# A change to a kernel

A Trainium2 kernel in raw Bass. Each change is traced through the code before it is run; then its result is given, and at the end why.

## The inputs

From the reference program:

~~~python
kernel_name = 'mk_adaln_attn_ffn_d2_seqx_r8_00ec2e'
~~~

The reference program's inputs, by name, type and shape:

~~~text
x: float32 [4, 256, 256]
fside_BxSxS_0: float32 [4, 256, 256]
cond_512: float32 [4, 64]
L0_cond_w: float32 [256]
L0_cond_u: float32 [256]
L0_attn_Wq: float32 [256, 256]
L0_attn_bq: float32 [256]
L0_attn_Wk: float32 [256, 256]
L0_attn_bk: float32 [256]
L0_attn_Wv: float32 [256, 256]
L0_attn_bv: float32 [256]
L0_attn_Wo: float32 [256, 256]
L0_attn_bo: float32 [256]
L0_cond2_w: float32 [256]
L0_cond2_u: float32 [256]
L0_ffn_W1: float32 [1024, 256]
L0_ffn_b1: float32 [1024]
L0_ffn_W2: float32 [256, 1024]
L0_ffn_b2: float32 [256]
L1_cond_w: float32 [256]
L1_cond_u: float32 [256]
L1_attn_Wq: float32 [256, 256]
L1_attn_Wk: float32 [256, 256]
L1_attn_Wv: float32 [256, 256]
L1_attn_Wb: float32 [256, 16]
L1_attn_bb: float32 [16]
L1_attn_Wo: float32 [256, 256]
L1_cond2_w: float32 [256]
L1_cond2_u: float32 [256]
L1_ffn_wg: float32 [256, 8]
L1_ffn_fc1_w: float32 [8, 256, 1024]
L1_ffn_fc1_b: float32 [8, 1024]
L1_ffn_fc2_w: float32 [8, 1024, 256]
L1_ffn_fc2_b: float32 [8, 256]
~~~

## The kernel

This version passes the check below. Parts that the changes do not touch are left out, as marked.

~~~python
from contextlib import ExitStack
import numpy as np
import concourse.bass as bass
from concourse import mybir
F32 = mybir.dt.float32
F32R = mybir.dt.float32r
BF16 = mybir.dt.bfloat16
I32 = mybir.dt.int32
ALU = mybir.AluOpType
ACT = mybir.ActivationFunctionType
AX = mybir.AxisListType
P = 128
B, T, D = 4, 256, 256
N = B * T
CT = D // P
H = 16
HD = D // H
HALF = HD // 2
QT = T // P
VW = HD + 1
NW = 2
NV = 3
GH = 4
NG = H // GH
NGS = (H // GH, 3 * H // GH)
HID = 1024
MT = HID // P
E = 8
CAP = 2 * N // E
TD = 64
NT = N // P
BLK = 32
NB = P // BLK
NS = T // BLK
HQ = 4
Q4 = H // HQ
QP = Q4 // 2
KG = 9
KP = 8
NK = 3
VB = Q4 * HD + Q4
RUNS_Q = ((0, 1), (0, 2), (1, 3), (0, 1))
RUNS_K = ((0, 2), (0, 2), (0, 1), (2, 3))
SROWS = sum(hi - lo for lo, hi in RUNS_Q) * HD
MROWS = SROWS + 2
MASKED = -1e30
NO_KEY = 1e20
TWO_BF16_ONES = float(np.array([0x3F803F80], np.uint32).view(np.float32)[0])
EXP30 = float(np.exp(np.float32(30.0)))
ROUND = 12582912.0
QMAX = 7.0
THRESHOLD = 0.05
SCORE_SCALE = 1.0 / HD ** 0.5
PRODUCTS = ((0, 0), (0, 1), (1, 0))
RINGS = {
    ("proj", 0): ("big", ("act", "dve")), ("proj", 1): ("mid", ("dve",)), ("vproj", None): ("mid", ("act", "dve")),
    ("scores", 0): ("big", ("dve",)), ("scores", 1): ("mid", ("dve",)),
    ("probs", 0): ("big", ("act",)), ("probs", 1): ("mid", ("act",)),
    ("kscores", None): ("mid", ("act",)), ("kdiag", None): ("mid", ("act",)), ("kprobs", None): ("mid", ("act",)),
    ("pv", 0): ("big", ("act",)), ("pv", 1): ("mid", ("act",)),
    ("otr", 0): ("big", ("dve",)), ("otr", 1): ("mid", ("dve",)),
    ("oT", 0): ("big", ("act",)), ("oT", 1): ("mid", ("act",)),
    ("wo", 0): ("big", ("dve",)), ("wo", 1): ("mid", ("dve",)),
    ("fc1", None): ("big", ("act",)), ("fc2", None): ("big", ("act",)),
    ("count", None): ("mid", ("act",)), ("ytok", None): ("mid", ("act",)), ("xtok", None): ("mid", ("act",)), ("dispT", None): ("small", ("dve",)),
    ("up", None): ("duo", ("dve",)), ("down", None): ("rest", ("dve",)),
    ("max", None): ("small", ("act",)), ("kmax", None): ("small", ("act",)),
    ("solve", None): ("small", ("dve",)),
    ("route", None): ("mid", ("dve",)), ("rank", None): ("small", ("dve",)),
    ("slots", None): ("small", ("dve",)), ("gates", None): ("small", ("dve",)),
}
BANKS = {"big": ((0, 1, 2), (3, 4, 5)), "mid": ((0,), (1,), (2,), (3,)), "small": ((6,), (7,)),
         "duo": ((0, 1), (3, 4)), "rest": ((2,), (5,))}
def ring_of(step):
    if (step[0], None) in RINGS:
        return RINGS[step[0], None]
    return RINGS.get((step[0], step[1] if len(step) > 1 else None))
def group_blocks(g):
    return (7,) if g < 2 else ((0, 6), (1, 5), (2, 4))[g // 2 - 1] if g < 8 else (3,)
def group_heads(g):
    return (0, Q4) if g == 8 else (g % 2 * QP, g % 2 * QP + QP)
def later_blocks(g):
    return ((0,), (1, 6), (2, 5), (3, 4))[g // 2]
def score_heads(j):
    t, r = divmod(j, 3)
    return (4 * t, 4 * t + 4) if r == 2 else (4 * t + 2 * r, 4 * t + 2 * r + 2)
def spread(chain, ahead):
    o = []
    for i, unit in enumerate(chain):
        o += [unit] + ahead[i * len(ahead) // len(chain):(i + 1) * len(ahead) // len(chain)]
    return o
def first_layer():
    units = [(0, 2), (1, 0), (0, 3), (1, 1), (2, 0), (2, 1), (1, 2), (3, 0), (2, 2), (1, 3), (3, 1), (2, 3), (3, 2), (3, 3)]
    stream = [("wkv", *units[0])]
    for i, unit in enumerate(units):
        stream += [("wkv", *units[i + 1])] if i + 1 < len(units) else []
        stream += [("back", *unit), ("weigh", *unit)]
    stream = iter(stream)
    order, vector = [], []
    def both(*steps):
        order.extend(steps)
        vector.extend(steps)
    def others(*steps):
        order.extend(steps)
    def vec(*steps):
        vector.extend(steps)
    def recur(n=1):
        for _ in range(n):
            step = next(stream)
            both(step)
            if step[0] == "wkv":
                both(("scale", *step[1:]))
    both(("keys", 0), ("values", 0), ("wkv", 0, 0), ("scale", 0, 0), ("keys", 1), ("back", 0, 0), ("weigh", 0, 0), ("gate", 0, 0))
    both(("values", 1), ("wkv", 0, 1), ("scale", 0, 1), ("back", 0, 1))
    others(("proj", 0, 0))
    vec(("proj", 0, 0))
    both(("largest", 0), ("split", 0, 0), ("weigh", 0, 1), ("gate", 0, 1), ("keys", 2), ("keys", 3), ("values", 2))
    recur(1)
    others(("proj", 0, 1))
    both(("values", 3), ("largest", 1))
    vec(("proj", 0, 1))
    both(("scores", 0, 0, 0), ("limit", 0), ("limit", 1))
    recur(1)
    both(("scores", 0, 0, 1), ("split", 0, 1), ("scores", 0, 0, 2))
    recur(1)
    both(("scores", 0, 0, 3), ("minus", 0, 0), ("max", 0, 0), ("ternary", 0))
    recur(1)
    for b in range(B):
        nxt, third, last = b + 1 < B, b + 2 < B, b - 1
        if third:
            both(("gate", 0, b + 2))
        both(("probs", 0, b, 0))
        if nxt:
            both(("scores", 0, b + 1, 0))
        if b:
            both(("oT", 0, last))
        recur()
        both(("probs", 0, b, 1))
        if nxt:
            both(("scores", 0, b + 1, 1))
        if third:
            others(("proj", 0, b + 2))
        if b:
            others(("wo", 0, last))
        recur()
        if third:
            vec(("proj", 0, b + 2))
        if b:
            vec(("wo", 0, last))
            both(("gate", 1, last))
        else:
            both(("ternary", 1))
        both(("probs", 0, b, 2))
        if nxt:
            both(("scores", 0, b + 1, 2))
        recur()
        both(("probs", 0, b, 3))
        if nxt:
            both(("scores", 0, b + 1, 3), ("minus", 0, b + 1))
        if b:
            others(("fc1", last, 0), ("fc1", last, 1))
        if nxt:
            others(("max", 0, b + 1))
        if third:
            both(("split", 0, b + 2))
        recur()
        recur()
        both(("pv", 0, b))
        if b == 0:
            both(("alpha", 0), ("alpha", 1))
        recur()
        if b:
            others(("fc2", last))
        others(("otr", 0, b))
        recur()
        if b:
            vec(("fc2", last))
        vec(("otr", 0, b))
        if b < B - 1:
            recur()
    last = B - 1
    both(("oT", 0, last))
    recur(2)
    both(("wo", 0, last), ("gate", 1, last))
    others(("fc1", last, 0), ("fc1", last, 1), ("fc2", last))
    for step in stream:
        both(step)
        if step[0] == "wkv":
            both(("scale", *step[1:]))
    vec(("fc2", last))
    both(("quant",))
    return order, vector
def make_order():
    def groups(kind, layer, b):
        n = {"kscores": KG, "kprobs": KP}.get(kind, NGS[layer])
        return [(kind, layer, b, j) for j in range(n)]
    o = first_layer()[0]
    def vproj(b):
        return [("vproj", b, 0), ("vproj", b, 1)]
    def pv(b):
        return [("pv", 1, b, 0), ("pv", 1, b, 1)]
    def otr(b):
        return [[("otr", 1, b, 0)], [("otr", 1, b, 1)]]
    def keys_then_queries(b):
        return [("proj", 1, b, 1), ("split", 1, b, 1), ("proj", 1, b, 0), ("split", 1, b, 0)]
    o += [("requant", 0), ("gate", 2, 0)] + keys_then_queries(0) + [("qload", 0)] + vproj(0) + [("requant", 1), ("gate", 2, 1)]
    o += keys_then_queries(1) + [("qload", 1)] + vproj(1) + [("requant", 2), ("requant", 3), ("gate", 2, 2)]
    o += groups("kscores", 1, 0) + [("kmax", 1, 0)] + groups("scores", 1, 0)[:6] + [("kdiag", 0, 0), ("kdiag", 0, 1), ("den", 0), ("blocks", 0)]
    o += groups("kprobs", 1, 0) + groups("scores", 1, 0)[6:] + [("minus", 1, 0), ("max", 1, 0)]
    o += groups("kscores", 1, 1) + [("kmax", 1, 1)] + keys_then_queries(2)
    o += [("kdiag", 1, 0), ("kdiag", 1, 1), ("den", 1), ("blocks", 1)] + groups("kprobs", 1, 1) + groups("probs", 1, 0) + [("qload", 2)] + vproj(2)
    def one_each(steps):
        return [[step] for step in steps]
    def queries(b):
        return one_each(groups("scores", 1, b)) + [[("minus", 1, b), ("max", 1, b)]]
    def out(b):
        return [[("oT", 1, b)], [("wo", 1, b), ("gate", 3, b)]]
    p1, p2, p3 = (one_each(groups("probs", 1, b)) for b in range(1, B))
    def inverted(b):
        return one_each(groups("kscores", 1, b)) + [[("kmax", 1, b)]], [[("kdiag", b, 0)], [("kdiag", b, 1), ("den", b), ("blocks", b)]]
    (k2, d2), (k3, d3) = inverted(2), inverted(3)
    ahead = [k2 + [[("gate", 2, 3)], [("proj", 1, 3, 1), ("split", 1, 3, 1)]] + d2 + [[("proj", 1, 3, 0), ("split", 1, 3, 0)]] + one_each(vproj(3))
             + queries(1),
             k3 + otr(0) + d3 + p1[:4] + [[("oT", 1, 0)]] + p1[4:8] + out(0)[1:] + p1[8:] + [[("qload", 3)]] + queries(2),
             otr(1) + p2[:4] + [[("oT", 1, 1)]] + p2[4:8] + out(1)[1:] + p2[8:]
             + queries(3),
             otr(2) + p3[:4] + [[("oT", 1, 2)]] + p3[4:8] + out(2)[1:] + p3[8:]]
    for b in range(B):
        solve = [[("inverse", b), ("solve", b, 0, 0), ("solve", b, 0, 1)]]
        for s in range(1, NS):
            solve += [[(kind, b, s - (kind == "update"), half) for half in range(2)] for kind in ("update", "solve")]
        o += sum(spread(solve, ahead[b]), [])
        if b + 2 < B:
            o += groups("kprobs", 1, b + 2)[:6]
        else:
            o += [("route", i) for i in range(B - 1) if b == B - 1] + [("count",)] * (b == B - 1)
        o += pv(b)
        if b + 2 < B:
            o += groups("kprobs", 1, b + 2)[6:]
    last = sum(out(B - 1), [])
    o += [("wfirst", 0, 0), ("otr", 1, B - 1, 0), ("otr", 1, B - 1, 1), ("wsplit", 0, 0), last[0], ("wfirst", 0, 1)] + last[1:]
    o += [("wfirst", 1, 0), ("wsplit", 0, 1), ("route", B - 1)] + [("ytok", i) for i in range(B)] + [("xtok", i) for i in range(B)]
    o += [("wfirst", 1, 1), ("choice", 0), ("choice", 1), ("rank", 0), ("rank", 1), ("onehot", 0), ("slots", 0), ("gather", 0)]
    o += [("wsplit", 1, 0), ("weights",), ("dispT", 0), ("gates", 0), ("up", 0, 0), ("onehot", 1), ("onehot", 2), ("slots", 1), ("gather", 1)]
    o += [("slots", 2), ("gather", 2), ("hsplit", 0, 0), ("up", 0, 1), ("wsplit", 1, 1), ("dispT", 1), ("onehot", 3), ("slots", 3)]
    for e in range(E - 2):
        o += [("hsplit", e, 1), ("wsplit", e + 2, 0), ("up", e + 1, 0), ("dispT", e + 2)]
        more = [("gather", e + 3)] if e + 3 < E else []
        o += more + [("hsplit", e + 1, 0), ("down", e, 0), ("down", e, 1)] + [("onehot", n) for n in range(e + 4, min(E, e + 5))]
        o += [("wsplit", e + 2, 1), ("up", e + 1, 1)] + [("slots", n) for n in range(e + 4, min(E, e + 5))]
    o += [("hsplit", E - 2, 1), ("up", E - 1, 0), ("hsplit", E - 1, 0), ("down", E - 2, 0), ("down", E - 2, 1), ("up", E - 1, 1),
          ("hsplit", E - 1, 1), ("down", E - 1, 0), ("down", E - 1, 1)]
    return o
ORDER = make_order()
def lag(order):
    o, held, solving = [], [], False
    for step in order:
        if step[0] == "den":
            o += held
            held = []
        chain = step[0] in ("inverse", "update", "solve", "den", "blocks")
        if step[0] == "inverse":
            solving = True
        if solving and not chain:
            if step[0:2] == ("gate", 2):
                o.append(step)
                continue
            if step[0] == "minus" or step[0] == "kscores" and step[3] == KG - 1:
                o += held + [step]
                held = []
                continue
# ... lines 272 to 279 left out
        if step[0] in ("update", "solve") and step[-1] == 1 or not solving:
# ... lines 281 to 283 left out
DVE_ORDER = lag(first_layer()[1] + ORDER[len(first_layer()[0]):])
assert all([s for s in DVE_ORDER if s[0] == k] == [s for s in ORDER if s[0] == k]
           for k in ("wkv", "weigh", "gate", "minus", "split"))
assert [s for s in DVE_ORDER if ring_of(s) and ring_of(s)[0] == "big" and "dve" in ring_of(s)[1]] == \
    [s for s in ORDER if ring_of(s) and ring_of(s)[0] == "big" and "dve" in ring_of(s)[1]]
def count_rings():
    seen = {r: 0 for r in BANKS}
    freed = {(r, s, e): 0 for r in BANKS for s in range(len(BANKS[r])) for e in ("act", "dve")}
    last = {}
    out = {}
    for step in ORDER:
# ... lines 295 to 298 left out
        n = seen[ring]
        slot = n % len(BANKS[ring])
        before = {}
        for bank in BANKS[ring][slot]:
            before.update(last.get(bank, {}))
        seen[ring] += 1
        after = {}
# ... lines 306 to 312 left out
USE = count_rings()
NUMBER = {}
for _step in ORDER:
    NUMBER[_step] = sum(1 for s in NUMBER if s[0] == _step[0])
CONSTS = {"ident": P, "tri": P, "ones": P, "cos": T, "sin": CT * T, "masks": 4 * P, "rev": E,
          "trash": 2 * NT}
CONST_W = sum(CONSTS.values())
CONST_AT = {}
# ... lines 321 to 324 left out
COLS = {"w": 4 * CT, "u": 4 * CT, "bq": CT, "bk": CT, "bo": CT, "b1": MT, "b2": CT, "fb1": E * MT}
COL_W = sum(COLS.values())
COL_AT = {}
# ... lines 328 to 331 left out
PARTS_W = 2 * 2 * (CT * HID + MT * D + MT * CAP + CT * CAP)
def program(nc, d):
    with ExitStack() as ctx:
        def sem(name):
            return ctx.enter_context(nc.semaphore(name))
        words = (nc.sbuf_usable_end - nc.sbuf_base) // 4 - 16
        with nc.sbuf_tensor("arena", [P, words], F32) as arena:
            pass
        ctx.enter_context(nc.sbuf_tensor("below_parts", [P, words - PARTS_W], F32))
        psum = ctx.enter_context(nc.psum_tensor("psum", [P, 8, 512], F32))
        top = [0]
        def take(n, at=None):
            if at is None:
                at, top[0] = top[0], top[0] + n
                assert top[0] <= words, (top[0], words)
            return arena[:, at:at + n]
        def v3(ap, a):
            return ap.rearrange("p (a b) -> p a b", a=a)
# ... lines 350 to 356 left out
        QK, KQ, QK_STRICT, KQ_STRICT = range(4)
# ... lines 358 to 365 left out
        G = [v3(take(CT * N), CT) for _ in range(2)]
# ... lines 367 to 387 left out
        otok = v3(take(QT * D), QT)
        oT = v3(take(CT * T), CT)
        mnegs = {k: take(QT * H) for k in ("max", "kmax")}
        mparts = {k: take(QT * H).bitcast(BF16) for k in ("max", "kmax")}
        mT = [take(P // 2).bitcast(BF16) for _ in range(2)]
        rec = take(QT * H)
# ... lines 394 to 419 left out
        def oraw(layer, b):
            return v3(oraw0 if layer == 0 else invT[b % 2], 4)
# ... lines 422 to 436 left out
        def parts_of(name, rows, n):
            return [[ctx.enter_context(nc.sbuf_tensor(f"{name}_{which}_parts{i}", [P, rows, n], F32R))
                     for which in ("first", "second")] for i in range(2)]
# ... lines 440 to 442 left out
        w_parts = [fc1_parts, parts_of("fc2", MT, D)]
        rows_order = [s for s in ORDER if s[0] in ("max", "kmax")]
        tern_flat = take(CT * HID, at=r1 + 4 * (H * T // 2))
        oraw0 = take(QT * H * 32, at=r1 + 5 * (H * T // 2))
# ... lines 447 to 449 left out
        def tern_tmp(i):
            return v3(tern_flat, (CT, MT)[i])
        def tern_junk(i):
            return v3(prob_flat[:, i * CT * HID:(i + 1) * CT * HID], (CT, MT)[i])
        def tern_part(i, k):
            return small[:, 8 + 3 * i + k:9 + 3 * i + k]
        def limit(i, k):
            return small[:, 24 + 2 * i + k:25 + 2 * i + k]
        def x_count(g, b):
            return (g - 1) * B + b + 1
        def stack_of(name, layer, b):
            return b % (NK if layer and name == "k" else 2)
        def stack_count(name, layer, b):
            loads = [(l, i) for l in range(layer + 1) for i in range(B) if (l, i) <= (layer, b) and (l or name != "kq")
                     and stack_of(name, l, i) == stack_of(name, layer, b)]
            return 16 * len(RUNS_Q) * len(loads)
        def row_count(name, layer, b):
            n = b // 2 + 1
            if layer and name == "q":
                n += B // 2
            return 16 * n * (1 if name == "q" else HQ)
        R = {}
        rt_at = [0]
        def ra(n):
            rt_at[0] += n
            return rt[:, rt_at[0] - n:rt_at[0]]
# ... lines 476 to 489 left out
        def big(slot, bank):
            return psum[:, 3 * slot + bank, :]
        def wide(slot):
            return psum[:, 3 * slot:3 * slot + 2, :]
        def bank_of(slot):
            return psum[:, slot, :]
        def one(layer, slot):
            return bank_of(slot) if layer else wide(slot)[:, 0, :]
        def heads_of(layer, slot, j):
            if layer:
                first, last = score_heads(j)
                n = last - first
                return [(n == QP, first, last, bank_of(slot).rearrange("p (h t) -> p h t", h=n))]
            return [(True, j * GH, (j + 1) * GH, wide(slot).rearrange("p a (h t) -> p (a h) t", h=2)),
                    (False, j * GH, (j + 1) * GH, big(slot, 2).rearrange("p (h t) -> p h t", h=GH))]
        def block_cols(slot, heads, most, n):
            at = 0 if n == most else heads * most
            return bank_of(slot)[:, at:at + heads * n].rearrange("p (q n) -> p q n", q=heads)
        def score_cols(slot, g, s):
            first, last = group_heads(g)
            return block_cols(slot, last - first, (group_blocks(g)[-1] + 1) * BLK, (s + 1) * BLK)
        def later_cols(slot, g, s):
            return block_cols(slot, QP, T - (later_blocks(g)[0] + 1) * BLK, T - (s + 1) * BLK)
        def acc(half):
            return psum[:, 4 + half, :].rearrange("p (q i) -> p q i", q=QP)
        def single(slot):
            return psum[:, 6 + slot, :]
# ... lines 517 to 522 left out
        ones_ready = sem("ones_rows_ready")
# ... lines 524 to 536 left out
        parts_ready = [sem(f"{n}_parts_ready") for n in ("q", "k")]
# ... lines 538 to 574 left out
        HALVES = [slice(i * H // 2, (i + 1) * H // 2) for i in range(2)]
        def bt(b):
            return slice(b * T, (b + 1) * T)
        def wait_done(eng, step, by):
            ring, slot, n, before, after = USE[step]
            eng.wait_ge(freed[ring, slot, by], after[by])
        def wait_pe(eng, step):
            eng.wait_ge(written[USE[step][0]], USE[step][2] + 1)
        Z_PER_B = 2 * (NS - 1)
        def z_count(b, s, half):
            return Z_PER_B * b + 2 * (s - 1) + half + 1
        def upd_count(b, s, half):
            return Z_PER_B * b + 2 * s + half + 1
        @block.sync
        def _(sp):
# ... lines 590 to 603 left out
            def load_half(e, i):
                if e >= NW:
                    sp.wait_ge(w_second[i], e - NW + 1)
                sp.dma_start(fcw[e % NW][i], d[("fc1", "fc2")[i]][e]).then_inc(w_loaded[e % NW], 16)
            def load_expert(e):
                for i in range(2):
                    load_half(e, i)
            def load_stack(name, layer, b, i, runs):
                at = stack_of(name, layer, b)
                rows = d["parts"][layer * B + b, i].rearrange("a c (e h) t -> (a c e) h t", h=H)
                r = 0
                for lo, hi in runs:
                    sp.dma_start(stack[name, at][r:r + (hi - lo) * HD, :, :], rows[lo * HD:hi * HD, :, :]
                                 ).then_inc(stacked[name, at], 16)
                    r += (hi - lo) * HD
            for step in ORDER:
                kind = step[0]
                if kind == "split":
                    layer, b = step[1:3]
                    n = layer * B + b
                    of = step[3:] or (1, 0)
                    for o in of:
                        sp.wait_ge(parts_ready[o], n + 1)
                        sp.dma_start(d["parts"][n, 1 - o].rearrange("a c p t -> p a c t"),
                                     part[:, o].rearrange("p a (c t) -> p a c t", c=CT)).then_inc(parts_stored[o], 16)
                    if 1 in of:
                        sp.wait_ge(parts_stored[1], 16 * (n + 1))
                        if layer == 0 and b >= 2:
                            wait_pe(sp, ("probs", 0, b - 2, NGS[0] - 1))
                        elif layer == 1:
                            wait_pe(sp, ("probs", 0, b + 2, NGS[0] - 1) if b < 2 else ("probs", 1, max(0, b - NK), NGS[1] - 1)
                                    if b >= NK else ("fc2", B - 1))
                        load_stack("k", layer, b, 0, RUNS_K)
                        if layer:
# ... lines 638 to 641 left out
                            elif b >= 2:
                                wait_pe(sp, ("kprobs", 1, b - 2, KP - 1))
                            load_stack("kq", layer, b, 0, RUNS_Q)
                    if layer == 0:
                        sp.wait_ge(parts_stored[0], 16 * (n + 1))
                        load_stack("q", layer, b, 1, RUNS_Q)
                elif kind == "qload":
                    b = step[1]
                    sp.wait_ge(parts_stored[0], 16 * (B + b + 1))
                    wait_pe(sp, ("probs", 0, b + 2, NGS[0] - 1) if b < 2 else ("probs", 1, b - 2, NGS[1] - 1))
                    load_stack("q", 1, b, 1, RUNS_Q)
                elif kind in ("max", "kmax"):
                    _, layer, b = step
                    name = "q" if kind == "max" else "kq"
# ... lines 656 to 678 left out
                elif kind == "pv" and step[1] == 1 and step[2] and step[3] == 0:
                    b = step[2]
                    wait_pe(sp, ("probs", 1, b, NGS[1] - 1))
                    if b == B - 1:
                        sp.wait_ge(w_loaded[0], 16)
                    for e, i in (((1, 1),), ((0, 0),), ((0, 1), (1, 0)))[b - 1]:
                        load_half(e, i)
                    if b == B - 1:
                        wait_pe(sp, ("vproj", B - 1, 1))
                        sp.dma_start(b2b, d["fb2"].rearrange("(o e) c -> o e c", o=1).to_broadcast([P, E, D])).then_inc(b2_loaded, 16)
                elif kind in ("ytok", "xtok"):
# ... lines 690 to 701 left out
        def _(pe):
            def acquire(step):
                ring, slot, n, before, after = USE[step]
                for key in before:
                    pe.wait_ge(freed[key], before[key])
                return slot
            def mm(out, lhsT, rhs, start=True, stop=True):
                return nc.tensor.matmul(out, lhsT, rhs, start=start, stop=stop)
            def wrote(step, ins):
                ins.then_inc(written[USE[step][0]], 1)
            count = {}
            for step in ORDER:
                kind = step[0]
                i = count.get(kind, 0)
                count[kind] = i + 1
                if kind == "proj":
                    layer, b = step[1:3]
                    g = 0 if layer == 0 else 2
                    pe.wait_ge(gated, NUMBER["gate", g, b] + 1)
                    if b == 0:
                        pe.wait_ge(loaded[f"att{layer}"], 16 * (5 if layer == 0 else 3))
# ... lines 723 to 731 left out
                        for t in range(QT):
                            for ci in range(CT):
                                tok = b * T + t * P
                                last = mm(big(slot, 2)[:, t * D:(t + 1) * D], y[:, ci, tok:tok + P], wv[:, ci, :],
                                          ci == 0, ci == CT - 1)
                    wrote(step, last)
                elif kind == "vproj":
                    _, b, a = step
                    if b == 0:
                        pe.wait_ge(loaded["wv1"], 32)
                    slot = acquire(step)
                    for s in range(a * NB, (a + 1) * NB):
                        for ci in range(CT):
                            tok = b * T + s * BLK
                            for hh in range(HQ):
                                out = bank_of(slot)[hh * BLK:(hh + 1) * BLK, (s % NB) * VB:(s % NB + 1) * VB]
                                last = mm(out, G[0][:, ci, tok:tok + BLK], wvb[:, ci, hh, :], ci == 0, ci == CT - 1)
                    wrote(step, last)
                elif kind == "kscores":
                    _, layer, b, g = step
                    if g == 0:
                        pe.wait_ge(stacked["kq", b % 2], stack_count("kq", layer, b))
                        pe.wait_ge(stacked["k", stack_of("k", layer, b)], stack_count("k", layer, b))
                    slot = acquire(step)
                    q_, k_ = stack["kq", b % 2], stack["k", stack_of("k", layer, b)]
                    mask = maskb[:, QK_STRICT, :]
                    blocks = group_blocks(g)
                    first, end = group_heads(g)
                    for s in blocks:
                        n = (s + 1) * BLK
                        for q in range(first, end):
                            for hh in range(HQ):
                                h = hh * Q4 + q
                                mm(score_cols(slot, g, s)[hh * BLK:(hh + 1) * BLK, q - first, :], q_[0:SROWS, h, s * BLK:(s + 1) * BLK],
                                   k_[0:SROWS, h, 0:n], s == blocks[0] and q == first, False)
                    for s in blocks:
                        n = (s + 1) * BLK
                        for hh in range(HQ):
                            rows = slice(hh * BLK, (hh + 1) * BLK)
                            last = mm(score_cols(slot, g, s)[rows, :, n - BLK:n], identb[:, rows],
                                      mask[:, rows].unsqueeze(1).to_broadcast([P, end - first, BLK]), False, s == blocks[-1])
                    wrote(step, last)
                elif kind == "kdiag":
                    _, b, a = step
                    pe.wait_ge(mrows["kq", b % 2], row_count("kq", 1, b))
                    if b == 0:
                        pe.wait_ge(ones_ready, NK)
                    slot = acquire(step)
                    q_, k_ = stack["kq", b % 2], stack["k", stack_of("k", 1, b)]
                    mask = maskb[:, KQ_STRICT, :]
                    for m in range(BLK // 2):
                        s, q = divmod(a * BLK // 2 + m, Q4)
                        for hh in range(HQ):
                            h = hh * Q4 + q
                            cols_ = slice(s * BLK, (s + 1) * BLK)
                            mm(bank_of(slot)[hh * BLK:(hh + 1) * BLK, m * BLK:(m + 1) * BLK], k_[0:MROWS, h, cols_],
                               q_[0:MROWS, h, cols_], m == 0, False)
                    for hh in range(HQ):
                        rows = slice(hh * BLK, (hh + 1) * BLK)
                        last = mm(bank_of(slot)[rows, :].rearrange("p (m i) -> p m i", i=BLK), identb[:, rows],
                                  mask[:, rows].unsqueeze(1).to_broadcast([P, BLK // 2, BLK]), False, True)
                    wrote(step, last)
                elif kind == "kprobs":
                    _, layer, b, g = step
                    slot = acquire(step)
                    q_, k_ = stack["kq", b % 2], stack["k", stack_of("k", layer, b)]
                    for s in later_blocks(g):
                        cols_ = later_cols(slot, g, s)
                        for q in range(g % 2 * QP, g % 2 * QP + QP):
                            for hh in range(HQ):
                                h = hh * Q4 + q
                                last = mm(cols_[hh * BLK:(hh + 1) * BLK, q % QP, :],
                                          k_[0:MROWS, h, s * BLK:(s + 1) * BLK], q_[0:MROWS, h, (s + 1) * BLK:T])
                    wrote(step, last)
                elif kind == "scores":
                    _, layer, b, j = step
                    par = b % 2
                    if j == 0:
                        pe.wait_ge(stacked["q", par], stack_count("q", layer, b))
                        pe.wait_ge(stacked["k", stack_of("k", layer, b)], stack_count("k", layer, b))
                        if i == 0:
                            pe.wait_ge(casts_ready, 4)
                    slot = acquire(step)
                    q_, k_ = stack["q", par], stack["k", stack_of("k", layer, b)]
                    mask = maskb[:, QK, :]
                    for late, first, end, out in heads_of(layer, slot, j):
                        rows, n = (slice(P, T), T) if late else (slice(0, P), P)
                        for h in range(first, end):
                            mm(out[:, h - first, :], q_[0:SROWS, h, rows], k_[0:SROWS, h, 0:n], layer == 0 or h == first, False)
                            if layer == 0:
                                last = mm(out[:, h - first, n - P:n], identb, mask, False, True)
                        if layer:
                            last = mm(out[:, :, n - P:n], identb, mask.unsqueeze(1).to_broadcast([P, end - first, P]), False, True)
                    wrote(step, last)
                elif kind in ("max", "kmax"):
                    n = rows_order.index(step)
                    pe.wait_ge(mparts_ready[kind], NUMBER[step] + 1)
                    slot = acquire(step)
                    out = single(slot)[:, 0:P // 2].bitcast(BF16)
                    wrote(step, nc.tensor.transpose(out[0:2 * QT * H, :], mparts[kind], identb))
                elif kind == "probs":
                    _, layer, b, j = step
                    par = b % 2
                    if j == 0:
                        pe.wait_ge(mrows["q", par], row_count("q", layer, b))
                        if b == 0:
                            pe.wait_ge(ones_ready, NK if layer else 2)
                    slot = acquire(step)
                    q_, k_ = stack["q", par], stack["k", stack_of("k", layer, b)]
# ... lines 841 to 850 left out
                elif kind == "pv":
                    layer, b = step[1:3]
                    wait_done(pe, ("probs", layer, b, NGS[layer] - 1), "act")
                    if layer == 0:
                        wait_done(pe, ("proj", 0, b), "dve")
                        val = vflat[b % NV]
                    else:
# ... lines 858 to 866 left out
                    wrote(step, last)
                elif kind == "otr":
                    layer, b = step[1:3]
                    wait_done(pe, ("pv", layer, b, 1) if layer else ("pv", 0, b), "act")
# ... lines 871 to 877 left out
                    wrote(step, last)
                elif kind == "oT":
                    _, layer, b = step
                    wait_done(pe, ("otr", 1, b, 1) if layer else ("otr", 0, b), "dve")
                    slot = acquire(step)
                    out = v3(one(layer, slot), CT)
# ... lines 884 to 888 left out
                elif kind == "wo":
                    _, layer, b = step
                    wait_done(pe, ("oT", layer, b), "act")
                    slot = acquire(step)
                    out = v3(one(layer, slot), CT)
                    for co in range(CT):
                        for ci in range(CT):
                            last = mm(out[:, co, :], wo[:, ci, co * P:(co + 1) * P], oT[:, ci, :],
                                      ci == 0, ci == CT - 1)
                    wrote(step, last)
                elif kind == "fc1":
                    _, b, half = step
                    if i == 0:
                        pe.wait_ge(tern_ready, 2)
                    pe.wait_ge(gated, NUMBER["gate", 1, b] + 1)
                    slot = acquire(step)
                    out = wide(slot).rearrange("p a (m t) -> p (a m) t", m=2)
# ... lines 906 to 920 left out
                elif kind == "update":
                    _, b, s, half = step
                    wait_done(pe, ("solve", b, s, half), "dve")
                    if s == 0:
                        wait_done(pe, ("kprobs", 1, b, KP - 1), "act")
                        if b == 0:
                            pe.wait_ge(pad_ready, 1)
# ... lines 928 to 935 left out
                elif kind == "solve":
                    _, b, s, half = step
                    if s == 0:
                        pe.wait_ge(invT_ready, b + 1)
                        wait_done(pe, ("vproj", b, 1), "act")
                    else:
                        pe.wait_ge(z_ready, z_count(b, s, half))
# ... lines 943 to 951 left out
                elif kind == "route":
                    b = step[1]
                    pe.wait_ge(gated, NUMBER["gate", 3, b] + 1)
                    pe.wait_ge(loaded["att1"], 16 * 4)
                    slot = acquire(step)
# ... lines 957 to 979 left out
                    def earlier(out, rows):
                        mm(out, trib, rows, True, False)
                        for t in range(NT - 1):
                            last = mm(out[:, t + 1:], onesb, rows[:, t:t + 1].to_broadcast([P, NT - 1 - t, E]), False, t == NT - 2)
                        return last
# ... lines 985 to 1049 left out
        def _(act):
            own = [0]
            def step_(ins):
                own[0] += 1
                ins.then_inc(act_own, 1)
            def settle():
                act.wait_ge(act_own, own[0])
            def filled(step):
                wait_pe(act, step)
                return USE[step][1]
            def give_back(step, ins):
                ins.then_inc(freed[USE[step][0], USE[step][1], "act"], 1)
            A = nc.scalar.activation
# ... lines 1063 to 1066 left out
            for step in ORDER:
# ... lines 1068 to 1109 left out
                elif kind == "proj" and step[1] == 0:
# ... lines 1111 to 1113 left out
                    if n:
                        for o in range(2):
                            act.wait_ge(parts_ready[o], n)
                            act.wait_ge(parts_stored[o], 16 * n)
                    for o, bias in ((0, col["bq"]), (1, col["bk"])):
# ... lines 1119 to 1187 left out
                elif kind == "pv":
                    layer, b = step[1:3]
                    slot = filled(step)
                    if layer == 0:
                        if b:
                            wait_pe(act, ("otr", 0, b - 1))
                    else:
                        wait_pe(act, ("solve", b, NS - 1, 1))
# ... lines 1196 to 1236 left out
                elif kind == "fc2":
                    b = step[1]
                    slot = filled(step)
                    if b:
                        wait_pe(act, ("pv", 0, b) if b < B - 1 else ("oT", 0, b))
                    for c in range(CT):
                        ins = A(ffn[b][:, c, :], big(slot, 0)[:, c * T:(c + 1) * T], ACT.Identity,
# ... lines 1244 to 1292 left out
        def _(dve):
            V = nc.vector
            own = [0]
            def st(ins):
                own[0] += 1
                ins.then_inc(dve_own, 1)
            def settle():
                dve.wait_ge(dve_own, own[0])
            def link(ins):
                st(ins)
                settle()
            def filled(step):
                wait_pe(dve, step)
                return USE[step][1]
            def give_back(step, ins):
                ins.then_inc(freed[USE[step][0], USE[step][1], "dve"], 1)
            def after_give_back(step):
                wait_done(dve, step, "dve")
            def r3(name, s=None):
                return v3(R[name] if s is None else R[name][s], NT)
            def e8(ap):
                return ap.unsqueeze(2).to_broadcast([P, NT, E])
# ... lines 1315 to 1330 left out
            for step in DVE_ORDER:
# ... lines 1332 to 1363 left out
                elif kind == "weigh":
# ... lines 1365 to 1377 left out
                    if c == 2:
                        wait_pe(dve, ("proj", 0, b))
                    elif c == 3:
                        wait_pe(dve, ("fc1", b, 1))
# ... lines 1382 to 1411 left out
                elif kind == "split":
# ... lines 1413 to 1419 left out
                    else:
                        of, o = (1, 0), slice(0, 2)
                        wait_done(dve, ("proj", layer, b), "act")
                    link(V.tensor_tensor(qf[:, o], qf[:, o], part[:, o, 0], ALU.subtract))
                    link(V.tensor_copy(part[:, o, 1], qf[:, o]))
                    for i in of:
                        V.tensor_tensor(part[:, i, 2], qf[:, i], part[:, i, 1], ALU.subtract).then_inc(parts_ready[i], 1)
                    for i in of:
                        dve.wait_ge(parts_ready[i], n + 1)
                elif kind == "kscores":
                    _, layer, b, g = step
# ... lines 1431 to 1440 left out
                    if g == 0 and b:
                        wait_pe(dve, ("kmax", 1, b - 1))
                        wait_done(dve, ("kscores", layer, b - 1, KG - 1), "act")
                    link(V.tensor_scalar_min(hi, mneg[:, ss, qs], NO_KEY))
                    link(V.scalar_tensor_tensor(out=lo, in0=mneg[:, ss, qs], scalar=NO_KEY, in1=hi, op0=ALU.min,
                                                op1=ALU.subtract))
                    V.tensor_tensor(nbias.rearrange("p (s q) -> p s q", q=Q4)[:, ss, qs], hi, lo, ALU.add).then_inc(nbias_ready, 1)
                    if g == KG - 1:
                        dve.wait_ge(nbias_ready, NUMBER[step] + 1)
                        V.nop().then_inc(mparts_ready["kmax"], 1)
                elif kind == "scores":
                    _, layer, b, j = step
# ... lines 1453 to 1569 left out
                elif kind == "den":
                    b = step[1]
                    wait_done(dve, ("kscores", 1, b, KG - 1), "act")
                    link(V.tensor_scalar_max(ncc[b], ncc[b], 1e-20))
                    link(V.reciprocal(ncc[b], ncc[b]))
                    link(V.scalar_tensor_tensor(out=ncc[b], in0=ncc[b], scalar=-1.0, in1=beta[b % 2], op0=ALU.mult,
                                                op1=ALU.mult))
                elif kind == "blocks":
                    b = step[1]
                    if b >= 2:
                        dve.wait_ge(inv_ready, b - 1)
                    wait_done(dve, ("kdiag", b, 1), "act")
                    st(V.transpose(cTs[b % 2], ncc[b]))
                    st(V.transpose(blkAs[b % 2].rearrange("p (i j) -> p i j", i=BLK), diag.rearrange("p (n i) -> p i n", i=BLK)))
                    settle()
                    V.nop().then_inc(blocks_ready, 1)
                elif kind == "inverse":
                    b = step[1]
                    dve.wait_ge(inv_ready, b + 1)
                    if b >= 2:
                        wait_pe(dve, ("otr", 1, b - 2, 1))
                    V.transpose(invT[b % 2].rearrange("p (n i) -> p i n", i=BLK),
                                blkX.rearrange("p (i j) -> p i j", i=BLK)).then_inc(invT_ready, 1)
# ... lines 1593 to 1687 left out
                elif kind == "weights":
# ... lines 1689 to 1691 left out
                    for i in range(2):
                        st(V.tensor_tensor(R["gate"][i], R["m"][i], R["rec"], ALU.mult))
                    settle()
                    st(V.tensor_tensor(r3("t1"), r3("oh", 0), e8(R["gate"][0]), ALU.mult))
                    link(V.tensor_tensor(r3("free"), r3("oh", 1), e8(R["gate"][1]), ALU.mult))
                    link(V.tensor_tensor(R["t1"], R["t1"], R["free"], ALU.add))
                    share, half = (R[k].rearrange("p (n s) -> p n s", s=2) for k in ("share", "half"))
# ... lines 1699 to 1743 left out
                elif kind == "down":
                    _, e, s = step
                    slot = filled(step)
                    dve.wait_ge(bias_ready, 2 * e + s + 1)
                    row = eo[e % 2][:, s, :]
                    settle()
                    ins = V.scalar_tensor_tensor(out=row, in0=big(slot, 2)[:, 0:D], scalar=slot_gate[:, 2 * e + s:2 * e + s + 1],
                                                 in1=row, op0=ALU.mult, op1=ALU.add)
                    give_back(step, ins)
        @block.gpsimd
        def _(pool):
            own = [0]
            def link(ins):
                own[0] += 1
                ins.then_inc(pool_own, 1)
                pool.wait_ge(pool_own, own[0])
            RED = bass.bass_isa.ReduceOp
            G_ = nc.gpsimd
            def ones_rows(par):
                two = stack["k", par][SROWS:MROWS, :, :].rearrange("p h t -> p (h t)").bitcast(F32)
                G_.memset(two, TWO_BF16_ONES).then_inc(ones_ready, 1)
                pool.wait_ge(ones_ready, par + 1)
            ones_rows(0)
            ones_rows(1)
            for flat in vflat + [uflat]:
                G_.memset(flat, 1.0).then_inc(aug_ready, 1)
            for step in ORDER:
                kind = step[0]
                if kind == "largest":
                    i = step[1]
                    pool.wait_ge(tern_in, i + 1)
                    G_.partition_all_reduce(small[:, 34 + i:35 + i], small[:, 32 + i:33 + i], P, RED.max
                                            ).then_inc(tern_max, 1)
                    pool.wait_ge(tern_max, i + 1)
                elif kind == "ternary":
                    i = step[1]
                    pool.wait_ge(tern_above, 2 * (i + 1))
                    pool.wait_ge(tern_abs, i + 1)
                    G_.partition_all_reduce(small[:, 16 + 3 * i:19 + 3 * i], small[:, 8 + 3 * i:11 + 3 * i], P, RED.add
                                            ).then_inc(tern_sum, 1)
                    pool.wait_ge(tern_sum, i + 1)
                elif kind == "quant":
                    pool.wait_ge(amax_in, 1)
                    G_.partition_all_reduce(small[:, 65:66], small[:, 64:65], P, RED.max).then_inc(amax_out, 1)
                    pool.wait_ge(amax_out, 1)
                elif kind == "qload" and step[1] == 0:
                    pool.wait_ge(parts_ready[0], B + 1)
                    wait_done(pool, ("fc2", B - 1), "act")
                    pool.wait_ge(gate_ready, NUMBER["weigh", 3, B - 1] + 1)
                    ones_rows(2)
                    G_.memset(ublk, 0.0).then_inc(pad_ready, 1)
                elif kind == "wo" and step[1] == 0 and step[2] == B - 1:
                    wait_pe(pool, step)
                    for w_, n_ in ((wq, "wq1"), (wk, "wk1"), (wo, "wo1")):
                        G_.dma_start(w_, d[n_]).then_inc(loaded["att1"], 16)
                elif kind == "blocks":
                    b = step[1]
                    if b == B - 1:
                        wait_pe(pool, ("vproj", B - 1, 1))
                        G_.dma_start(wgate, d["wg"]).then_inc(loaded["att1"], 16)
                    pool.wait_ge(blocks_ready, b + 1)
                    if b:
                        pool.wait_ge(invT_ready, b)
                    A3 = blkAs[b % 2].rearrange("p (i j) -> p i j", i=BLK)
                    X3 = blkX.rearrange("p (i j) -> p i j", i=BLK)
                    link(G_.tensor_tensor(A3, A3, cTs[b % 2].unsqueeze(2).to_broadcast([P, BLK, BLK]), ALU.mult))
                    link(G_.memset(blkX, 0.0))
                    link(G_.affine_select(out=X3, in_=X3, compare_op=ALU.not_equal, fill=1.0, base=0,
                                          pattern=[[1, BLK], [-1, BLK]], channel_multiplier=0))
                    for k in range(BLK - 1):
                        rows, w = BLK - 1 - k, k + 1
                        tmp = blkT[:, 0:rows * w].rearrange("p (i j) -> p i j", i=rows)
                        link(G_.tensor_tensor(tmp, A3[:, k + 1:BLK, k:k + 1].to_broadcast([P, rows, w]),
                                              X3[:, k:k + 1, 0:w].to_broadcast([P, rows, w]), ALU.mult))
                        ins = G_.tensor_tensor(X3[:, k + 1:BLK, 0:w], X3[:, k + 1:BLK, 0:w], tmp, ALU.add)
                        if k < BLK - 2:
                            link(ins)
                        else:
                            ins.then_inc(inv_ready, 1)
                            pool.wait_ge(inv_ready, b + 1)
                elif kind == "gather":
                    e = step[1]
                    if e == 0:
                        pool.wait_ge(ytok_stored, 16 * B)
                    if e >= 2:
                        wait_pe(pool, ("dispT", e - 2))
                    pool.wait_ge(ids_ready, e + 1)
                    for s in range(2):
                        G_.indirect_dma_start(out=dtok[e % 2][:, s, :], out_offset=None, in_=d["disp"][0:N, :],
                                              in_offset=bass.IndirectOffsetOnAxis(ap=ids[:, 2 * e + s:2 * e + s + 1], axis=0)
                                              ).then_inc(dtok_loaded[e % 2], 16)
                elif kind == "down":
                    _, e, s = step
                    if e == 0 and s == 0:
                        pool.wait_ge(xtok_stored, 16 * B)
                    if e and s == 0:
                        pool.wait_ge(scattered, 16 * 2 * e)
                    wait_done(pool, step, "dve")
                    G_.indirect_dma_start(out=d["out"], out_offset=bass.IndirectOffsetOnAxis(
                        ap=ids[:, 2 * e + s:2 * e + s + 1], axis=0), in_=eo[e % 2][:, s, :], in_offset=None, compute_op=ALU.add
                    ).then_inc(scattered, 16)
def _tables():
# ... lines 1846 to 1857 left out
    out["rev"] = np.tile(E - np.arange(E), (P, 1))
    out["trash"] = E * CAP + np.arange(2 * NT)[None, :] * P + p[:, None]
    return np.concatenate([np.asarray(out[k], np.float32) for k in CONSTS], axis=1)
def _rows(a):
    return np.ascontiguousarray(a.reshape(-1, P, a.shape[-1]).transpose(1, 0, 2))
def _col(a):
    return a.reshape(-1, P).T
def kernel(**inputs):
# ... lines 1866 to 1886 left out
    for name, arr in arrays.items():
        arrays[name] = np.ascontiguousarray(arr)
        d[name] = nc.dram_tensor(name, arr.shape, mybir.dt.from_np(arr.dtype), kind="ExternalInput").ap()
    d["parts"] = nc.dram_tensor("parts", (2 * B, 2, 3, CT, P, T), BF16, kind="Internal").ap()
    d["disp"] = nc.dram_tensor("dispatched", (E * CAP + 2 * N, D), F32, kind="Internal").ap()
    d["eo"] = nc.dram_tensor("expert_rows", (E * CAP, D), F32, kind="Internal").ap()
    d["out"] = nc.dram_tensor("out", (N, D), F32, kind="ExternalOutput").ap()
# ... lines 1894 to 1897 left out
~~~

## The check

Each version is built for the chip and then run in the instruction-level simulator with its race detector on. The run must end, and the outputs must be finite and agree with the reference within bounds. A version can fail by a data race, a semaphore race, a deadlock, NaN or inf, wrong values, a read of memory that it has not written, or a refusal by the build. The simulator fills memory that was never written with NaN and refuses most reads of bytes that still belong to an earlier tile. The race detector takes semaphore waits and drains, with what follows from them, as order. Queue order serves between TensorE's matmuls and transposes, except in the row-tile case below; on another engine it does not order a compute instruction's write after an earlier compute instruction's read, whatever the distance. It also counts as data races, when nothing orders them, two engines on one PSUM bank and 32-partition quadrant, reads included; two matmuls from different row tiles of one tiling mode into one bank and quadrant; and two Pool instructions in which different Q7 cores both read or both write the same 16 partitions, the cores being counted from each operand's start partition. A wait on an engine's compute instruction covers its earlier compute instructions. Most reads of SBUF or PSUM bytes last written under another tensor's name are refused, padding included.

## Change 1, to the kernel above

~~~diff
--- before.py
+++ after.py
@@ -201,14 +201,16 @@
         return [("pv", 1, b, 0), ("pv", 1, b, 1)]
     def otr(b):
         return [[("otr", 1, b, 0)], [("otr", 1, b, 1)]]
-    def keys_then_queries(b):
-        return [("proj", 1, b, 1), ("split", 1, b, 1), ("proj", 1, b, 0), ("split", 1, b, 0)]
-    o += [("requant", 0), ("gate", 2, 0)] + keys_then_queries(0) + [("qload", 0)] + vproj(0) + [("requant", 1), ("gate", 2, 1)]
-    o += keys_then_queries(1) + [("qload", 1)] + vproj(1) + [("requant", 2), ("requant", 3), ("gate", 2, 2)]
-    o += groups("kscores", 1, 0) + [("kmax", 1, 0)] + groups("scores", 1, 0)[:6] + [("kdiag", 0, 0), ("kdiag", 0, 1), ("den", 0), ("blocks", 0)]
-    o += groups("kprobs", 1, 0) + groups("scores", 1, 0)[6:] + [("minus", 1, 0), ("max", 1, 0)]
-    o += groups("kscores", 1, 1) + [("kmax", 1, 1)] + keys_then_queries(2)
-    o += [("kdiag", 1, 0), ("kdiag", 1, 1), ("den", 1), ("blocks", 1)] + groups("kprobs", 1, 1) + groups("probs", 1, 0) + [("qload", 2)] + vproj(2)
+    def keys(b):
+        return [("proj", 1, b, 1), ("split", 1, b, 1)]
+    def queries_of(b):
+        return [("proj", 1, b, 0), ("split", 1, b, 0)]
+    o += [("requant", 0), ("gate", 2, 0)] + keys(0) + vproj(0) + [("requant", 1), ("requant", 2), ("requant", 3), ("gate", 2, 1)]
+    o += groups("kscores", 1, 0) + [("kmax", 1, 0)] + keys(1) + [("kdiag", 0, 0), ("kdiag", 0, 1), ("den", 0), ("blocks", 0)]
+    o += queries_of(0) + [("qload", 0)] + groups("kprobs", 1, 0) + queries_of(1) + [("qload", 1)] + vproj(1)
+    o += groups("kscores", 1, 1) + [("kmax", 1, 1), ("gate", 2, 2)] + groups("scores", 1, 0)[:6]
+    o += [("kdiag", 1, 0), ("kdiag", 1, 1), ("den", 1), ("blocks", 1)] + groups("scores", 1, 0)[6:] + [("minus", 1, 0), ("max", 1, 0)]
+    o += keys(2) + groups("kprobs", 1, 1)
     def one_each(steps):
         return [[step] for step in steps]
     def queries(b):
@@ -219,11 +221,12 @@
     def inverted(b):
         return one_each(groups("kscores", 1, b)) + [[("kmax", 1, b)]], [[("kdiag", b, 0)], [("kdiag", b, 1), ("den", b), ("blocks", b)]]
     (k2, d2), (k3, d3) = inverted(2), inverted(3)
-    ahead = [k2 + [[("gate", 2, 3)], [("proj", 1, 3, 1), ("split", 1, 3, 1)]] + d2 + [[("proj", 1, 3, 0), ("split", 1, 3, 0)]] + one_each(vproj(3))
-             + queries(1),
+    p0 = one_each(groups("probs", 1, 0))
+    mixed = [unit for pair in zip(k2, p0) for unit in pair] + p0[len(k2):]
+    ahead = [mixed + [[("gate", 2, 3)], keys(3)] + d2 + [queries_of(2), [("qload", 2)]] + one_each(vproj(2)) + [queries_of(3)]
+             + one_each(vproj(3)) + queries(1),
              k3 + otr(0) + d3 + p1[:4] + [[("oT", 1, 0)]] + p1[4:8] + out(0)[1:] + p1[8:] + [[("qload", 3)]] + queries(2),
-             otr(1) + p2[:4] + [[("oT", 1, 1)]] + p2[4:8] + out(1)[1:] + p2[8:]
-             + queries(3),
+             otr(1) + p2[:4] + [[("oT", 1, 1)]] + p2[4:8] + out(1)[1:] + p2[8:] + queries(3),
              otr(2) + p3[:4] + [[("oT", 1, 2)]] + p3[4:8] + out(2)[1:] + p3[8:]]
     for b in range(B):
         solve = [[("inverse", b), ("solve", b, 0, 0), ("solve", b, 0, 1)]]
~~~

### Trace

1. The diff, hunk by hunk, without judgement.
 - Hunk 1a: `keys_then_queries(b)` becomes `keys(b)` (`proj`/`split` with index 1) and `queries_of(b)` (index 0). It touches `part`, `qf`, `parts_ready`, `parts_stored`.
 - Hunk 1b: the layer-1 opening is re-ordered. After `gate 2,0` come `keys(0)`, `vproj(0)`, the three `requant` steps, `gate 2,1`, `kscores 1,0`, `kmax`, `keys(1)`, both `kdiag 0`, `den 0`, `blocks 0`, and only then `queries_of(0)` and `("qload", 0)`. It touches the stacks q, k, kq, `ones_ready`, `pad_ready`, and the mid ring.
 - Hunk 1c: `scores 1,0`, `gate 2,2`, `kscores 1,1` and `keys(2)` move. `probs 1,0`, `qload 2` and `vproj(2)` leave this opening.
 - Hunk 2: `ahead[0]` interleaves 10 units of `k2` with the 12 of `p0`, then has `gate 2,3`, `keys(3)`, `d2`, `queries_of(2)`, `qload 2`, `vproj(2)`, `queries_of(3)`, `vproj(3)`, `queries(1)`. The `ahead[2]` edit only joins lines.

2. Step set. Is any step lost or doubled? Keys 0..3 appear once each, and so do queries 0..3. `vproj` 0 and 1 are in the opening, 2 and 3 in `ahead[0]`. `qload` 0, 1 are in the opening, 2 in `ahead[0]`, 3 in `ahead[1]`. `requant` 0..3 and `gate 2` 0..3 are all there. `zip(k2, p0)` takes 10 of each and `p0[len(k2):]` adds the last two. `scores 1,0` is 6 plus 6. The set is unchanged, so `NUMBER` and `USE` have every key that is asked for.

3. The order asserts. `split` and `gate` must keep one order in ORDER and DVE_ORDER. Before the first `inverse`, `solving` is False and the printed part of `lag` holds nothing back on its account. In `ahead[0]` the only gate is `gate 2,3`, appended directly, and the splits appear as 3/1, 2/0, 3/0. Some lines of `lag` are left out, so whether they keep that order cannot be shown in full. The big ring has no layer-1 steps, so its assert does not see this change. No printed line makes an assert fail.

4. Stack k, three slots: b = 0, 1, 2, 0. `split 1,3,1` on SP waits `("probs", 1, 0, 11)`. In ORDER all of `p0` comes before `keys(3)`, so PE need not pass that split to get there. For b = 2 the wait is on `("fc2", B - 1)`, far back. This slot use closes with that `wait_pe`.

5. Stack kq, two slots. `split 1,2,1` waits `("kprobs", 1, 0, KP - 1)`, which is earlier in ORDER than `keys(2)`. `split 1,3,1` waits `("kprobs", 1, 1, 7)`, the end of the opening. Both close with `wait_pe(sp, ("kprobs", 1, b - 2, KP - 1))`. The conditions for b < 2 are in lines left out.

6. Stack q. `qload 2` waits `("probs", 1, 0, 11)`, and `p0` precedes it. `qload 0` waits `("probs", 0, 2, 3)`, in layer 0. Its store wait is `16 * (B + b + 1)` = 80, met by four layer-0 stores and the one of `split 1,0,0`. Closed by those waits.

7. Now the ones rows of stack k slot 2. Who increments `ones_ready`? Pool runs `ones_rows(0)` and `ones_rows(1)` at its start, which gives 2. The third call, `ones_rows(2)`, is in Pool's branch `kind == "qload" and step[1] == 0`. Each call waits for `par + 1`, so the running value is 1, 2, 3 and these three calls are the count.

8. Who needs the third? PE in `kdiag`: `if b == 0: pe.wait_ge(ones_ready, NK)`, and `NK = 3`. This is at `("kdiag", 0, 0)`. Before the change, `("qload", 0)` stood well before `("kdiag", 0, 0)`. After it, the order is `kdiag 0,0`, `kdiag 0,1`, `den 0`, `blocks 0`, `proj 1,0,0`, `split 1,0,0`, `qload 0`. So the question is whether Pool can reach 3 while PE stands at `kdiag 0,0`.

9. Pool walks the same ORDER. It meets `blocks 0` before `qload 0` and executes `pool.wait_ge(blocks_ready, b + 1)`, that is 1. DVE raises `blocks_ready` in `blocks 0`, after `wait_done(dve, ("kdiag", b, 1), "act")`. ACT gives that bank back only after `filled(step)`, hence after PE has written `kdiag 0,1`. PE has not, being at the wait of `kdiag 0,0`. That is a cycle: PE on Pool's `ones_rows(2)`, Pool on DVE, DVE on ACT, ACT on PE.

10. Would Pool get through if `blocks 0` did not stop it? Its `qload 0` branch begins with `pool.wait_ge(parts_ready[0], B + 1)`, that is 5. Layer 0 supplies 4 (one per `split 0,b`, with both `i` in `of`). The fifth is from `split 1,0,0` on DVE, which uses the product of `proj 1,0,0`. PE issues that after `kdiag 0,0`. `split 1,0,1` raises only `parts_ready[1]`, matching SP's `of = step[3:]`. So there is a second cycle, independent of the first.

11. Could another engine move PE on? The `kdiag` branch has only the `mrows` wait, then the `ones_ready` wait, then `acquire`. DVE's `lag` cannot help, because PE and Pool both iterate over ORDER itself. Left-out lines of ACT, DVE or SP could in principle touch `ones_ready`, but `ones_rows` would then race its own waits of `par + 1`. The printed Pool calls account for all NK counts.

12. Does the run get as far as that wait? `kscores 1,0` needs kq and k loads of `split 1,0,1` only, each 16 * 4 = 64 per load, and `keys(0)` comes first. `keys(1)` waits for `("probs", 0, 3, 3)`, in layer 0. `proj 1,1,1` needs `gate 2,1`, which precedes it. PE therefore has no printed obstacle before `kdiag 0,0`. If one existed it would be a stall as well.

13. Other places, briefly. `pad_ready` is first waited on at `update 0,0`, after `qload 0` in ORDER, so it is only a consequence. The `requant` steps moved up have their bodies in lines left out, and no race can be claimed from them. `vproj(2)` and `vproj(3)` read `G[0]` after `gate 2,2` and `gate 2,3`, with the same per-batch proj waits on `gated` earlier on PE.

14. Weighing. The cycle at `ones_ready` >= 3 holds on every schedule, since semaphore waits on in-order queues form it. Steps 4 to 6 close. A race in the unseen `requant` code or a `lag` assert is only possible. The forecast is that PE stops at `("kdiag", 0, 0)` with `ones_ready` at 2 and Pool stops at `blocks 0`, so the run never ends.

Verdict before the run: it deadlocks (chance of passing: 2 in 100).

### Result

The version deadlocked.

~~~text
DeadlockException: Deadlock detected!
simulate(): machine quiescent with 9 timeline(s) still parked — deadlock:
  Core 0: PL waits for DVE, DVE waits for ACT, ACT waits for PE, PE waits for PL.
  Core 0: PL is stuck at I-10280 (TensorTensor, kernel.py:1812): blocks_ready (Sem188) is 0 and must be >= 1. DVE I-8805 (EventSemaphore, just before kernel.py:1410) would add 1, but comes 2 instructions after I-8802, where DVE is stuck; 3 more instructions would add to it.
  Core 0: DVE is stuck at I-8802 (StreamTranspose, kernel.py:1585): mid_slot2_freed_by_act (Sem124) is 3 and must be >= 4. ACT I-7178 (Activation, kernel.py:1167) would add 1, but comes 3 instructions after I-7174, where ACT is stuck; 37 more instructions would add to it.
  Core 0: ACT is stuck at I-7174 (EventSemaphore, just before kernel.py:1167): mid_psum_written (Sem112) is 13 and must be >= 14. PE I-1866 (Matmult, kernel.py:712) would add 1, but comes 68 instructions after I-1798, where PE is stuck; 211 more instructions would add to it.
  Core 0: PE is stuck at I-1798 (EventSemaphore, just before kernel.py:712): ones_rows_ready (Sem143) is 2 and must be >= 3. PL I-10415 (Memset, kernel.py:1767) would add 1, but comes 68 instructions after I-10280, where PL is stuck.
  Core 0: SP is stuck at I-170 (DMACopy, kernel.py:630): q_parts_ready (Sem
~~~

## Trying a fix

Steps 7 to 10 found this: PE holds at `ones_rows_ready` 2 of 3, Pool at `blocks_ready` 0 of 1. Pool must fill slot 2 before `blocks 0`, on a wait that `queries_of(0)` does not feed; `("split", 1, 0, 1)` supplies both.

~~~diff
--- before.py
+++ after.py
@@ -1790,6 +1790,6 @@
                     G_.partition_all_reduce(small[:, 65:66], small[:, 64:65], P, RED.max).then_inc(amax_out, 1)
                     pool.wait_ge(amax_out, 1)
-                elif kind == "qload" and step[1] == 0:
-                    pool.wait_ge(parts_ready[0], B + 1)
+                elif step == ("split", 1, 0, 1):
+                    pool.wait_ge(parts_ready[1], B + 1)
                     wait_done(pool, ("fc2", B - 1), "act")
                     pool.wait_ge(gate_ready, NUMBER["weigh", 3, B - 1] + 1)
~~~

Pool now fills the rows once DVE has raised `parts_ready[1]` to 5, which needs only `proj 1,0,1`; both cycles of the trace are gone. `fc2` and the last `weigh` are still waited on, and both memsets still precede `blocks 0`. `ublk` is cleared one projection earlier, so an unseen alias with the query buffers could race. The larger risk is a second fault in the reordered steps, whose ACT and DVE bodies are partly unprinted. Chance of passing: 66 in 100.

The patched version gave wrong values.

~~~text
output 0 (4, 256, 256): relative error 8.498e-02 (under 2e-2 is asked for); farthest at (2, 38, 13): 1.2455837726593018 for 2.763075828552246
~~~

### A second try, on top of the first

The deadlock is gone, so the first cause and patch held; an ordering fault that it hid now shows. The message puts the farthest element at (2, 38, 13), in batch 2. `den` multiplies by `beta[b % 2]`. `VB = Q4 * HD + Q4` gives `vproj` `Q4` columns beyond the values, so it likely supplies `beta`. Before the change `vproj(2)` stood ahead of `den 2`; change 1's `ahead[0]` puts `d2`, holding `("den", 2)`, before `one_each(vproj(2))`. `den 2` then reads `beta[0]` as batch 0 left it: initialised, ordered and wrong. Batches 0, 1 and 3 still have `vproj` first. The repair must put both `vproj(2)` steps before `d2`. `gate 2,2` and `keys(2)` already precede them, and `lag` emits held steps before `den`, so DVE keeps that order.

~~~diff
--- before.py
+++ after.py
@@ -224,5 +224,5 @@
     p0 = one_each(groups("probs", 1, 0))
     mixed = [unit for pair in zip(k2, p0) for unit in pair] + p0[len(k2):]
-    ahead = [mixed + [[("gate", 2, 3)], keys(3)] + d2 + [queries_of(2), [("qload", 2)]] + one_each(vproj(2)) + [queries_of(3)]
+    ahead = [mixed + [[("gate", 2, 3)], keys(3)] + one_each(vproj(2)) + d2 + [queries_of(2), [("qload", 2)]] + [queries_of(3)]
              + one_each(vproj(3)) + queries(1),
              k3 + otr(0) + d3 + p1[:4] + [[("oT", 1, 0)]] + p1[4:8] + out(0)[1:] + p1[8:] + [[("qload", 3)]] + queries(2),
~~~

`den 2` now follows batch 2's own `vproj`, as it does for the other batches, while `den 0` has long read `beta[0]`. The set and number of units stay the same. The projection of `keys(3)`, two `vproj` and two `kdiag` now follow each other on four mid slots, so DVE must free the first in time; the left-out part of `lag` decides that. That `beta` comes from `vproj` is also inferred. Chance of passing: 80 in 100.

The patched version passed the check.

The pass bears out that batch 2 went wrong through the place of `vproj(2)`; that it writes `beta` is still a guess at left-out lines (not run on a chip). The two patches together cure both faults and give up only `vproj(2)` behind `d2`. "Pool must fill slot 2 before `blocks 0`" is too strong: `kdiag 0` reads slot 0, so its `NK` wait could be lowered instead, with the `ublk` memset still put ahead of `blocks 0`. "The repair must put both `vproj(2)` steps before `d2`" is too strong as well: if they write `beta`, they need only stand before `("den", 2)`, and could follow the two `kdiag` steps. Neither alternative was run.

## Why change 1 failed

The first rule comes from code and message: a wait cannot be met by an increment queued behind something that depends on the waiter. Before the change `("qload", 0)`, with Pool's third `ones_rows` call, stood ahead of both `kdiag 0` and `("blocks", 0)`, which kept the wait for `NK` harmless. The first patch puts the call ahead of both again, on `("split", 1, 0, 1)`; `("qload", 0)` itself stays behind them. A chip would hang too; the Trainium skill's page on debugging hangs lists unsatisfiable semaphore waits as a cause.

The second rule comes from the code and the two later runs: a buffer indexed by `b % 2` holds what was last written, so its reader for batch `b` has to stand after batch `b`'s writer and before the next batch's writer of the same parity. Waits that keep the accesses apart do not show whose value is read. The old opening had `vproj(2)` ahead of everything in `ahead[0]`, and so of `den 2`. That `vproj` is the writer of `beta` remains likely, as its drain is left out.

The trace in hindsight. The forecast was right about the deadlock, and steps 7 to 9 decided it; the message prints their ring link for link. Step 10's second cycle is real in the code, the message's SP line is consistent with it, and the patched version has neither cycle. Recounted: 10 and 12 units in step 2, 80 in step 6, 5 in step 10, 64 per load in step 12.

The trace did not see the second fault, which the deadlock hid. Step 13 looked at `vproj(2)` for its read of `G[0]` and left `den 2` out, though `d2` stands before `vproj(2)` in the diff. A full step set, as in step 2, says nothing of which value a step reads.

Step 11's exclusion of hidden increments was partly a guess, and step 12's clear path to `kdiag` rested on left-out lines; the message settles both. The doubts in steps 3 and 13 about `lag` and `requant` came to nothing: the build got past the asserts, and the patched version passed with the `requant` steps where change 1 put them.

To carry over. When a step list shared by several engines is re-ordered, take each semaphore whose increment hangs on a named step (here `ones_ready` on `("qload", 0)`) and see whether the step still precedes every wait for that count. Where it does not, check that neither the increment's own waits nor an earlier wait on the incrementing engine depends on the waiter; if none does, the later place makes no deadlock at that wait. Then take each buffer that batches share by parity (here `beta[b % 2]`) and check that the batch's own writer still precedes its reader, with no other batch's writer of the same buffer between them.
